# A change to a kernel

A Trainium2 kernel in raw Bass. Each change is traced through the code before it is run; then its result is given, and at the end why.

## The inputs

From the reference program:

~~~python
kernel_name = 'mk_xattn_ffn_d1_seqx_r4_6e8ebe'
~~~

The reference program's inputs, by name, type and shape:

~~~text
x: float32 [32, 128, 256]
ctx_1024: float32 [32, 128, 256]
L0_xattn_Wq: float32 [256, 256]
L0_xattn_Wk: float32 [256, 256]
L0_xattn_Wv: float32 [256, 256]
L0_xattn_Wo: float32 [256, 256]
L0_ffn_gate_w: float32 [256, 8]
L0_ffn_w1: float32 [8, 256, 1024]
L0_ffn_w2: float32 [8, 1024, 256]
~~~

## The kernel

This version passes the check below. Parts that the changes do not touch are left out, as marked.

~~~python
import math
from contextlib import ExitStack
import concourse.bass as bass
import numpy as np
from concourse import mybir
F32, F16 = mybir.dt.float32, mybir.dt.float16
I32, U32 = mybir.dt.int32, mybir.dt.uint32
ACT, ALU, AX = mybir.ActivationFunctionType, mybir.AluOpType, mybir.AxisListType
def key_block_counts(batch_blocks):
    seq, block = 512, 64
    nb = seq // block
    total = nb * nb
# ... lines 13 to 35 left out
def build(nc, x, ctxt, wq, wk, wv, wo, gate_w, w1, w2, out):
    B, S, E = x.shape
    P = 128
# ... lines 39 to 41 left out
    H = E // D
    HH = H // 2
    BLK = 64
    NX = gate_w.shape[1]
    F = w1.shape[2]
    FC = F // P
    T = B * S
    G4 = 4
# ... lines 50 to 53 left out
    LCOL = NX * TCOL
    EPS = 1e-5
    VW = D + 1
    counts = key_block_counts(S // BLK)
    PIECE = F
# ... lines 59 to 66 left out
    with ctx:
# ... lines 68 to 71 left out
        WS = sb("expert_weights", [P, (NPIECE + 1) * 2 * PIECE], F16)
        WSF = WS[:, :].bitcast(F32)
# ... lines 74 to 77 left out
        def carve(n, dt):
            size = n * (4 if dt in (F32, I32, U32) else 2)
            a = region_at[0]
            region_at[0] += size // 4
            assert region_at[0] <= 8192
            v = R[:, a:region_at[0]]
            return v if dt == F32 else v.bitcast(dt)
# ... lines 85 to 113 left out
        mv = sb("bn_mv", [P, 2, G4, 2], F32)
        sd = sb("std", [P, 2, G4], F32)
        rstd = sb("rstd", [P, 2, G4], F32)
# ... lines 117 to 128 left out
        def sems(*names):
            tag = next(phases)
            return [ctx.enter_context(nc.semaphore(f"{tag}_{n}")) for n in names]
# ... lines 132 to 147 left out
        (weights_in, gate_in, ctx_in, x_in, absmax_done, gmax_done, chain, scales_done, ident_set, ident_done,
         weights_T, weights_hi, weights_split, consts_done, gate_hi) = sems(
            "weights_in", "gate_in", "ctx_in", "x_in", "absmax_done", "gmax_done", "chain", "scales_done",
            "ident_set", "ident_done", "weights_T", "weights_hi", "weights_split", "consts_done", "gate_hi")
        with nc.Block() as block:
            @block.sync
            def _(sp):
                for n, w in enumerate((wq, wk, wv, wo)):
                    sp.dma_start(wst[:, n], w.rearrange("(c p) n -> p c n", p=P)).then_inc(weights_in, 16)
                sp.dma_start(gst, gate_w.rearrange("(c p) n -> p c n", p=P)).then_inc(gate_in, 16)
                for q in range(4):
                    b0, b1 = q * B // 4, (q + 1) * B // 4
                    sp.dma_start(ctx_all[:, b0 * E:b1 * E].rearrange("p (b e) -> p b e", e=E), ctxt[b0:b1].rearrange("b s e -> s b e")).then_inc(ctx_in, 16)
                for q in range(4):
                    b0, b1 = q * B // 4, (q + 1) * B // 4
                    sp.dma_start(xres[:, b0:b1], x[b0:b1].rearrange("b s e -> s b e")).then_inc(x_in, 16)
                sp.wait_ge(x_in, 64)
# ... lines 165 to 180 left out
            def _(dve):
# ... lines 182 to 186 left out
                nc.vector.tensor_reduce(absmax[:, 0:4], wst.rearrange("p w c n -> p w (c n)"), AX.X, ALU.max,
                                        apply_absolute_value=True).then_inc(absmax_done, 1)
                dve.wait_ge(gate_in, 16)
                nc.vector.tensor_reduce(absmax[:, WG:WG + 1], gst, AX.XY, ALU.max,
                                        apply_absolute_value=True).then_inc(absmax_done, 1)
                dve.wait_ge(ctx_in, 64)
                nc.vector.tensor_reduce(absmax[:, CTX:CTX + 1], ctx_all, AX.X, ALU.max,
                                        apply_absolute_value=True).then_inc(absmax_done, 1)
# ... lines 195 to 203 left out
                nc.vector.tensor_scalar(gT[:, 0], gst, sc[:, WG:WG + 1], None, ALU.mult).then_inc(gate_hi, 1)
                dve.wait_ge(gate_hi, 1)
                nc.vector.scalar_tensor_tensor(gT[:, 1], gst, sc[:, WG:WG + 1], gT[:, 0], ALU.mult, ALU.subtract)\
                    .then_inc(weights_split, 1)
                for n in range(4):
                    dve.wait_ge(weights_hi, n + 1)
                    nc.vector.scalar_tensor_tensor(
                        WT[:, 1, n].rearrange("p c n -> p (c n)"), psb[n][:, :], sc[:, n:n + 1],
                        WT[:, 0, n].rearrange("p c n -> p (c n)"), ALU.mult, ALU.subtract).then_inc(weights_split, 1)
# ... lines 213 to 224 left out
            def _(act):
                act.wait_ge(scales_done, 1)
                for n in range(4):
                    act.wait_ge(weights_T, n + 1)
                    nc.scalar.activation(WT[:, 0, n].rearrange("p c n -> p (c n)"), psb[n][:, :], ACT.Copy,
                                         scale=sc[:, n:n + 1]).then_inc(weights_hi, 1)
        region_at[0] = aux_at[0] = 0
        xh = [carve(G4 * E, F32).rearrange("p (b e) -> p b e", b=G4) for _ in range(2)]
        cst = carve(G4 * E, F32).rearrange("p (b e) -> p b e", b=G4)
# ... lines 234 to 241 stand in the diff
         c_copied, w_ld0, w_ld1, amx_done, w_absmax, w_gmax, wchain) = sems(
            "mv_done", "sd_done", "rstd_done", "xh_done", "x_T", "c_T", "x_hi", "x_split",
            "c_hi", "c_split", "q_mm", "k_mm", "v_mm", "q_hi", "k_hi", "v_hi", "q_split", "k_split", "v_split",
            "st_q", "st_k", "st_v", "ones_set", "bn_done", "c_copied", "w_ld0", "w_ld1", "amx_done",
            "w_absmax", "w_gmax", "wchain")
        w_ld = [w_ld0, w_ld1]
        class Group:
            def __init__(self, i, o):
                self.i, self.o = i, o
                self.g = i * 2 + o
                self.par = o % 2
                self.turn = i + o // 2
            def next(self, d):
                return Group(self.i, self.o + d)
            def exists(self):
                return not isinstance(self.g, int) or 0 <= self.g < NG
            def row(self, b):
                if isinstance(self.g, int):
                    return xres[:, self.g * G4 + b, :]
                return xres[:, bass.ds(self.g * G4 + b, 1), :].rearrange("p a e -> p (a e)")
        def groups(eng, body, drain=0):
# ... lines 263 to 269 left out
        with nc.Block() as block:
            @block.sync
            def _(sp):
                def weight(w, m, gr):
                    sp.dma_start(
                        WSF[:, bass.ds((m * NX + gr.g) * CH + PIECE, CH)].rearrange("p (c n) -> p c n", n=w.shape[2]),
                        w[bass.ds(gr.g, 1)].rearrange("a (c p) n -> p (a c) n", p=P)).then_inc(w_ld[gr.par], 16)
# ... lines 277 to 282 stand in the diff
                            sp.wait_ge(ready, g + 1)
                            for s in range(2):
                                for c in range(EC):
                                    sp.dma_start(qkd[bass.ds(g, 1), s ^ w, :, c, w]
                                                 .rearrange("a d h m -> (a h) d m"), qk[:, w, s, c]).then_inc(st_sem, 16)
                    if nx.exists():
                        sp.wait_ge(c_T, nx.g + 1)
                        weight(w2, 1, nx)
                    if gr.exists():
                        sp.wait_ge(v_split, g + 1)
                        sp.dma_start(vd[bass.ds(g * G4, G4)].rearrange("b p n -> p b n"),
                                     vS.rearrange("p b s h v -> p b (s h v)")).then_inc(st_v, 16)
                groups(sp, body)
                sp.wait_ge(st_q, 16 * 4 * NG)
                sp.wait_ge(st_k, 16 * 4 * NG)
                sp.wait_ge(st_v, 16 * NG)
            @block.vector
            def _(dve):
                nc.vector.memset(vS[:, :, 0, :, D:VW], 1.0)
                nc.vector.memset(vS[:, :, 1, :, D:VW], 0.0).then_inc(ones_set, 1)
                def body(gr):
                    nx, g = gr.next(1), gr.g
                    if nx.exists():
                        for b in range(G4):
                            last = nc.vector.bn_stats(st[:, nx.par, b, :], nx.row(b))
# ... lines 308 to 310 left out
                        for b in range(G4):
                            last = nc.vector.bn_aggr(mv[:, nx.par, b, :], st[:, nx.par, b, :])
                        last.then_inc(mv_done, 1)
                        dve.wait_ge(sd_done, nx.g + 1)
                        nc.vector.reciprocal(rstd[:, nx.par, :], sd[:, nx.par, :]).then_inc(rstd_done, 1)
# ... lines 316 to 318 left out
                        for b in range(G4):
                            last = nc.vector.tensor_scalar(xh[nx.par][:, b, :], nx.row(b), mv[:, nx.par, b, 0:1],
                                                           rstd[:, nx.par, b:b + 1], ALU.subtract, ALU.mult)
                        last.then_inc(xh_done, 1)
                    if gr.exists():
                        for w, (hi, split, k) in enumerate(((q_hi, q_split, 2.0 ** -21), (k_hi, k_split, 2.0 ** -25))):
                            dve.wait_ge(hi, g + 1)
                            for c in range(EC):
                                last = nc.vector.scalar_tensor_tensor(qk[:, w, 1, c], psb[4 + 2 * w + c][:, :], k,
                                                                      qk[:, w, 0, c], ALU.mult, ALU.subtract)
                            last.then_inc(split, 1)
                    if nx.exists():
                        dve.wait_ge(x_hi, nx.g + 1)
                        for c in range(EC):
                            last = nc.vector.tensor_tensor(inT[:, nx.par, 0, 1, c], psb[c][:, :],
                                                           inT[:, nx.par, 0, 0, c], ALU.subtract)
                        last.then_inc(x_split, 1)
                        dve.wait_ge(c_hi, nx.g + 1)
                        for c in range(EC):
                            last = nc.vector.scalar_tensor_tensor(inT[:, nx.par, 1, 1, c], psb[2 + c][:, :],
                                                                  sc[:, CTX:CTX + 1], inT[:, nx.par, 1, 0, c],
# ... lines 340 to 350 stand in the diff
                                vS[:, b, 1, :, 0:D],
# ... lines 352 to 357 stand in the diff
                    .then_inc(w_absmax, 1)
                dve.wait_ge(w_gmax, 1)
                link = pow2_scales(dve, W1, W2 + 1, wchain, None)
                link(nc.vector.tensor_scalar(s_pre[:, :], pw[:, W1:W1 + 1], 2.0 ** -25, None, ALU.mult))
                link(nc.vector.tensor_scalar(s_hid[:, :], sc[:, W1:W1 + 1], 2.0 ** -8, None, ALU.mult))
                link(nc.vector.tensor_tensor(s_out[:, :], pw[:, W1:W1 + 1], pw[:, W2:W2 + 1], ALU.mult))
                link(nc.vector.tensor_scalar(s_out[:, :], s_out[:, :], 2.0 ** -20, None, ALU.mult))
# ... lines 365 to 368 left out
            def _(pool):
                def body(gr):
                    nx = gr.next(1)
                    if nx.exists():
                        if nx.o >= 1:
                            pool.wait_ge(c_T, nx.g)
                        nc.gpsimd.tensor_copy(cst.rearrange("p b e -> p (b e)"),
                                              ctx_all[:, bass.ds(nx.g * (G4 * E), G4 * E)]).then_inc(c_copied, 1)
                groups(pool, body)
                pool.wait_ge(w_absmax, 1)
                nc.gpsimd.partition_all_reduce(gmax[:, W1:W2 + 1], absmax[:, W1:W2 + 1], P, bass.bass_isa.ReduceOp.max)\
                    .then_inc(w_gmax, 1)
            @block.scalar
            def _(act):
                def body(gr):
                    nx, g = gr.next(1), gr.g
                    if nx.exists():
                        act.wait_ge(mv_done, nx.g + 1)
                        nc.scalar.activation(sd[:, nx.par, :], mv[:, nx.par, :, 1], ACT.Sqrt, bias=eps1[:, :],
                                             scale=2.0 ** -22).then_inc(sd_done, 1)
# ... lines 389 to 397 left out
                    if nx.exists():
# ... lines 399 to 407 left out
                        for c in range(EC):
                            last = nc.scalar.activation(inT[:, nx.par, 1, 0, c], psb[2 + c][:, :], ACT.Copy,
                                                        scale=sc[:, CTX:CTX + 1])
# ... lines 411 to 425 left out
            def _(pe):
# ... lines 427 to 433 left out
                def body(gr):
                    nx, g = gr.next(1), gr.g
                    if gr.exists():
                        pe.wait_ge(x_split, g + 1)
                        if gr.o >= 1:
                            pe.wait_ge(v_split, g)
                        project(4, WQ, inT[:, gr.par, 0]).then_inc(q_mm, 1)
                        pe.wait_ge(c_split, g + 1)
                        if gr.o >= 1:
                            pe.wait_ge(k_split, g)
                        project(6, WK, inT[:, gr.par, 1]).then_inc(k_mm, 1)
                    if nx.exists():
                        pe.wait_ge(xh_done, nx.g + 1)
                        for c in range(EC):
                            for b in range(G4):
                                last = nc.tensor.transpose(psb[c][:, b * P:(b + 1) * P],
                                                           xh[nx.par][:, b, c * P:(c + 1) * P], identf[:, :])
                        last.then_inc(x_T, 1)
                        pe.wait_ge(c_copied, nx.g + 1)
                        for c in range(EC):
                            for b in range(G4):
                                last = nc.tensor.transpose(psb[2 + c][:, b * P:(b + 1) * P],
                                                           cst[:, b, c * P:(c + 1) * P], identf[:, :])
                        last.then_inc(c_T, 1)
                    if gr.exists():
                        pe.wait_ge(q_split, g + 1)
                        for b in range(G4):
                            terms = [(a, s, c) for a, s in ((0, 0), (0, 1), (1, 0)) for c in range(EC)]
                            for n, (a, s, c) in enumerate(terms):
                                last = nc.tensor.matmul(psb[4 + b // 2][:, (b % 2) * E:(b % 2 + 1) * E],
                                                        inT[:, gr.par, 1, s, c, b * P:(b + 1) * P], WT[:, a, WV, c, :],
                                                        start=(n == 0), stop=(n == len(terms) - 1))
                        last.then_inc(v_mm, 1)
# ... lines 467 to 470 left out
        QK = [carve(2 * HH * P, F16).rearrange("p (w h n) -> p w h n", w=2, h=HH) for _ in range(4)]
        prob = [carve(UW, F32) for _ in range(2)]
        ph = carve(2 * 2 * UW, F16).rearrange("p (u s n) -> p u s n", u=2, s=2)
        VA = [beside(2 * 2 * H * VW, F16).rearrange("p (s k n) -> p s k n", s=2, k=2) for _ in range(2)]
# ... lines 475 to 483 left out
        (ld_s0, ld_s1, ld_s2, ld_s3, ld_v0, ld_v1, zeroed, sel_set, sel_done, scores, max_done, negm_done, m_T, m_copied, scoresT,
         exp_done, p_hi, p_split, pv_done, normed, o_T, o_hi, o_split, o_proj, x1_done, dchain, weighed,
         wp_hi, wp_split) = sems(
# ... lines 487 to 505 left out
            def exists(self):
                return not isinstance(self.u, int) or 0 <= self.u < NU
# ... lines 508 to 515 left out
        def batches(eng, body):
            for j in range(2):
                body(j, 0, j, True)
            with eng.Fori(1, B // 2) as i:
                for j in range(2):
                    body(i * 2 + j, i, j, False)
        with nc.Block() as block:
            @block.sync
            def _(sp):
                sp.wait_ge(zeroed, 6)
                def stacks(un):
                    g, t = un.i + un.o // TU, (un.o // 2 % G4) * S
                    src = qkd[bass.ds(g, 1), :, :, un.h, :, :, t:t + S]
                    for w in range(2):
                        sp.dma_start(QK[un.r][0:D, w], src[:, w, :, w].rearrange("a d h n -> (a d) h n"))\
                            .then_inc(ld_s[un.r], 16)
                    sp.dma_start(QK[un.r][D:3 * D].rearrange("p w h n -> p (w h) n"),
                                 src.rearrange("a s d w h n -> (a s d) (w h) n")).then_inc(ld_s[un.r], 16)
                def values(un):
                    for kb in range(2):
                        sp.dma_start(VA[un.j][kb * BLK:(kb + 1) * BLK, :, kb],
                                     vd[bass.ds(un.b, 1), kb * BLK:(kb + 1) * BLK, :]
                                     .rearrange("a p (s n) -> (a p) s n", s=2)).then_inc(ld_v[un.j], 16)
                def body(un):
                    nxt = un.next(3)
                    if nxt.exists():
                        if un.o >= 1:
                            sp.wait_ge(scoresT, un.u * 2)
                        stacks(nxt)
                    if un.h == 0 and un.exists():
                        if un.o >= 4:
                            sp.wait_ge(pv_done, un.b * 2 - 2)
                        values(un)
                for o in range(2):
                    stacks(Unit(0, o))
# ... lines 551 to 557 stand in the diff
                pool.wait_ge(sel_set, 2)
                for s in range(2):
                    for kb in range(2):
# ... lines 561 to 567 left out
                def body(un):
                    pr, done = un.next(-1), un.next(-3)
                    if done.exists():
                        pool.wait_ge(weighed, done.u + 1)
                        if done.o >= 4:
                            pool.wait_ge(o_T, done.b - 1)
                        t = otmp.rearrange("p (h k d) -> p h k d", h=HH, k=2)
                        o = ob[:, done.j, done.h * HH * D:(done.h + 1) * HH * D].rearrange("p (h d) -> p h d", d=D)
                        nc.gpsimd.tensor_tensor(o, t[:, :, 0, :], t[:, :, 1, :], ALU.add).then_inc(normed, 1)
                    if pr.exists():
                        pool.wait_ge(p_hi, pr.u + 1)
                        nc.gpsimd.tensor_tensor(ph[:, pr.h, 1], prob[pr.h], ph[:, pr.h, 0], ALU.subtract)\
                            .then_inc(p_split, 1)
# ... lines 581 to 586 stand in the diff
                    r = rec[:, h, :].rearrange("p (h k) -> p h k", k=2)
                    t = otmp.rearrange("p (h k d) -> p h k d", h=HH, k=2)
                    if step == 0:
                        dve.wait_ge(pv_done, u + 1)
                        nc.vector.reciprocal(r, po[:, :, :, D]).then_inc(dchain, 1)
                    elif step == 1:
                        dve.wait_ge(dchain, u * 2 + 1)
                        nc.vector.tensor_tensor(r, r, wcoef[:, :].unsqueeze(1).broadcast_to([P, HH, 2]), ALU.mult)\
                            .then_inc(dchain, 1)
                    else:
# ... lines 597 to 599 left out
                        nc.vector.tensor_tensor(t, po[:, :, :, 0:D], r.unsqueeze(3).broadcast_to([P, HH, 2, D]),
                                                ALU.mult).then_inc(weighed, 1)
                def weights_lo(un):
                    dve.wait_ge(wp_hi, un.u + 1)
                    nc.vector.scalar_tensor_tensor(
                        WS[:, bass.ds(un.b * (2 * PIECE) + (PIECE + un.h * HPC), HPC)],
                        WSF[:, bass.ds(un.b * PIECE + (PIECE + un.h * HPC), HPC)], wsc[:, bass.ds(un.b, 1)],
                        WS[:, bass.ds(un.b * (2 * PIECE) + un.h * HPC, HPC)], ALU.mult, ALU.subtract)\
                        .then_inc(wp_split, 1)
                def maximum(un, n):
                    dve.wait_ge(scores, un.u * 2 + (n + 1))
                    nc.vector.tensor_reduce(mxu[:, un.h, n * HH:(n + 1) * HH],
                                            psb[S0 + n][:, :].rearrange("p (g k) -> p g k", k=BLK), AX.X, ALU.max)\
                        .then_inc(max_done, 1)
                def body(un):
                    nx, done = un.next(1), un.next(-3)
# ... lines 616 to 651 left out
                    if un.h == 0 and ob_of.exists():
                        dve.wait_ge(o_hi, ob_of.b + 1)
                        nc.vector.tensor_tensor(oT[:, 1].rearrange("p c n -> p (c n)"), psb[OT][:, 0:E],
                                                oT[:, 0].rearrange("p c n -> p (c n)"), ALU.subtract).then_inc(o_split, 1)
                units(dve, body)
            @block.scalar
            def _(act):
                act.wait_ge(sel_done, 1)
                def exps(un, n):
# ... lines 661 to 664 left out
                    nc.scalar.activation(prob[h][:, n * 512:(n + 1) * 512], psb[ST0 + n][:, :], ACT.Exp,
                                         bias=pbias[:, :], scale=s_attn[:, :]).then_inc(exp_done, 1)
                def body(un):
                    pr = un.next(-1)
                    if pr.exists():
                        exps(pr, 0)
                    if un.exists():
                        u, h = un.u, un.h
                        act.wait_ge(m_T, u + 1)
                        if un.o >= 2:
                            act.wait_ge(scoresT, u * 2 - 2)
                        nc.scalar.activation(mT[0:4 * HH, h, :], psb[MI][0:4 * HH, 0:P // 2].bitcast(F16),
                                             ACT.Copy).then_inc(m_copied, 1)
                    if pr.exists():
                        exps(pr, 1)
                        act.wait_ge(exp_done, pr.u * 2 + 2)
                        if pr.o >= 2:
                            act.wait_ge(pv_done, pr.u - 1)
                        nc.scalar.activation(ph[:, pr.h, 0], prob[pr.h], ACT.Copy).then_inc(p_hi, 1)
                    if un.exists():
                        if un.o >= 2:
                            act.wait_ge(wp_split, un.b * 2 - 1)
                        nc.scalar.activation(WS[:, bass.ds(un.b * (2 * PIECE) + un.h * HPC, HPC)],
                                             WSF[:, bass.ds(un.b * PIECE + (PIECE + un.h * HPC), HPC)], ACT.Copy,
                                             scale=wsc[:, bass.ds(un.b, 1)]).then_inc(wp_hi, 1)
                units(act, body)
            @block.tensor
            def _(pe):
                pe.wait_ge(sel_done, 1)
                def body(un):
                    nx, done = un.next(1), un.next(-2)
                    if nx.exists():
                        pe.wait_ge(ld_s[nx.r], nx.turn * 48 + 48)
# ... lines 698 to 725 left out
                    if done.exists():
                        if done.h == 0:
                            pe.wait_ge(ld_v[done.j], done.turn * 32 + 32)
                        if done.o >= 2:
                            pe.wait_ge(weighed, done.u - 1)
                        pe.wait_ge(p_split, done.u + 1)
# ... lines 732 to 759 left out
        xn = [carve(G4 * E, F32).rearrange("p (b e) -> p b e", b=G4) for _ in range(2)]
        xrow = [carve(G4 * 2 * E, F16).rearrange("p (b s e) -> p b s e", b=G4, s=2) for _ in range(2)]
        xT2 = carve(G4 * 2 * E, F16).rearrange("p (b s c n) -> p b s c n", b=G4, s=2, c=EC)
# ... lines 763 to 765 left out
        (bn2, mv2, sd2, rstd2, xn_done, xr_hi, xr_split, xr_T, xr_cp, lg_mm, lg_cp, mx_done, ix_done, top_done,
         st0, st1) = sems("bn2", "mv2", "sd2", "rstd2", "xn_done", "xr_hi", "xr_split", "xr_T", "xr_cp", "lg_mm",
                          "lg_cp", "mx_done", "ix_done", "top_done", "st0", "st1")
        st_ = [st0, st1]
        with nc.Block() as block:
            @block.vector
            def _(dve):
                def body(gr):
                    nx, done = gr.next(1), gr.next(-1)
                    if nx.exists():
                        for b in range(G4):
                            last = nc.vector.bn_stats(st[:, nx.par, b, :], nx.row(b))
                        last.then_inc(bn2, 1)
                        dve.wait_ge(bn2, nx.g + 1)
                        dve.sem_inc(passed_dve, 1)
# ... lines 781 to 786 stand in the diff
                        nc.vector.tensor_copy(lg[:, j].rearrange("p b n -> p (b n)"), psb[4][:, 0:G4 * NX])\
                            .then_inc(lg_cp, 1)
                        dve.wait_ge(lg_cp, g + 1)
                        dve.sem_inc(passed_dve, 1)
                        for b in range(G4):
                            last = nc.vector.max(mx8[:, j, b, :], lg[:, j, b, :])
                        last.then_inc(mx_done, 1)
                        dve.wait_ge(mx_done, g + 1)
                        dve.sem_inc(passed_dve, 1)
# ... lines 796 to 812 stand in the diff
                        nc.vector.tensor_copy(IX[:, bass.ds(g * G4, G4), :], ix8[:, j, :, 0:2]).then_inc(top_done, 1)
                groups(dve, body, drain=1)
            @block.gpsimd
            def _(pool):
                def body(gr):
                    nx = gr.next(1)
                    if nx.exists():
                        pool.wait_ge(xr_hi, nx.g + 1)
                        nc.gpsimd.tensor_tensor(xrow[nx.par][:, :, 1, :], xn[nx.par], xrow[nx.par][:, :, 0, :],
                                                ALU.subtract).then_inc(xr_split, 1)
                groups(pool, body)
            @block.scalar
            def _(act):
                def body(gr):
                    nx, g = gr.next(1), gr.g
                    if nx.exists():
                        act.wait_ge(mv2, nx.g + 1)
                        nc.scalar.activation(sd[:, nx.par, :], mv[:, nx.par, :, 1], ACT.Sqrt, bias=eps1[:, :],
                                             scale=2.0 ** -22).then_inc(sd2, 1)
                        act.wait_ge(xn_done, nx.g + 1)
                        if nx.o >= 2:
                            act.wait_ge(lg_mm, nx.g - 1)
                            act.wait_ge(st_[nx.par], nx.turn * 16)
                        nc.scalar.activation(xrow[nx.par][:, :, 0, :], xn[nx.par], ACT.Copy).then_inc(xr_hi, 1)
                    if gr.exists():
                        act.wait_ge(xr_T, g + 1)
                        if gr.o >= 1:
                            act.wait_ge(lg_mm, g)
                        for n in range(2):
                            last = nc.scalar.activation(xT2[:, 2 * n:2 * n + 2].rearrange("p b s c n -> p (b s c n)"),
                                                        psb[n][:, :].bitcast(F16), ACT.Copy)
                        last.then_inc(xr_cp, 1)
                groups(act, body)
            @block.tensor
            def _(pe):
                def body(gr):
                    if not gr.exists():
                        return
                    g, j = gr.g, gr.par
                    pe.wait_ge(xr_split, g + 1)
                    if gr.o >= 1:
                        pe.wait_ge(xr_cp, g)
                    for b in range(G4):
                        bank = psb[b // 2][:, :].bitcast(F16).rearrange("p (b s c n) -> p b s c n", b=2, s=2, c=EC)
                        for s in range(2):
                            for c in range(EC):
                                last = nc.tensor.transpose(bank[:, b % 2, s, c, :], xrow[j][:, b, s, c * P:(c + 1) * P],
                                                           identh[:, :])
                    last.then_inc(xr_T, 1)
                    pe.wait_ge(xr_cp, g + 1)
                    if gr.o >= 1:
                        pe.wait_ge(lg_cp, g)
                    for b in range(G4):
                        terms = [(a, s, c) for a, s in ((0, 0), (0, 1), (1, 0)) for c in range(EC)]
                        for n, (a, s, c) in enumerate(terms):
                            last = nc.tensor.matmul(psb[4][:, b * NX:(b + 1) * NX], xT2[:, b, s, c, :], gT[:, a, c, :],
                                                    start=(n == 0), stop=(n == len(terms) - 1))
                    last.then_inc(lg_mm, 1)
                groups(pe, body)
            @block.sync
            def _(sp):
                def body(gr):
                    if gr.exists():
                        sp.wait_ge(xr_split, gr.g + 1)
                        sp.dma_start(xs[bass.ds(gr.g * (G4 * S), G4 * S), :].rearrange("(b p) n -> p b n", p=P),
                                     xrow[gr.par].rearrange("p b s e -> p b (s e)")).then_inc(st_[gr.par], 16)
                groups(sp, body)
                for j in range(2):
                    sp.wait_ge(st_[j], 16 * NG // 2)
        region_at[0] = 0
        upper = carve(P, F16)
        ones = carve(P, F16)
        zeros = carve(P, F16)
        iot = carve(LCOL, F16)
        iob = carve(B, F32)
# ... lines 888 to 893 stand in the diff
        cex = carve(B * NX, F16)
        rsel = carve(2 * B * NX, F32).rearrange("p (k b n) -> p k b n", k=2, b=B)
        rk = carve(2 * B, F32)
# ... lines 897 to 906 left out
        iotile = carve(NT, F32)
        cmp_ = carve(NT * NX, F32).rearrange("p (t n) -> p t n", n=NX)
        cmp2 = carve(NT * NX, F32).rearrange("p (t n) -> p t n", n=NX)
# ... lines 910 to 918 stand in the diff
                nc.gpsimd.iota(iota_i[:, :], [[1, LCOL]], base=0, channel_multiplier=0).then_inc(io_set, 1)
                pool.wait_ge(io_set, 1)
                nc.gpsimd.tensor_copy(iot, iota_i[:, :]).then_inc(io_set, 1)
                nc.gpsimd.tensor_copy(iotile, iota_i[:, 0:NT]).then_inc(io_set, 1)
                pool.wait_ge(io_set, 3)
                nc.gpsimd.iota(iota_i[:, 0:B], [[256, B]], base=0, channel_multiplier=0).then_inc(io_set, 1)
                nc.gpsimd.iota(iota_i[:, B:B + 2], [[1, 2]], base=1, channel_multiplier=2).then_inc(io_set, 1)
                pool.wait_ge(io_set, 5)
                nc.gpsimd.tensor_copy(iob, iota_i[:, 0:B]).then_inc(io_set, 1)
                nc.gpsimd.tensor_copy(pval, iota_i[:, B:B + 2]).then_inc(io_set, 1)
                nc.gpsimd.memset(ones, 1.0).then_inc(io_set, 1)
                nc.gpsimd.memset(zeros, 0.0).then_inc(io_set, 1)
                nc.gpsimd.memset(upper, 1.0).then_inc(io_set, 1)
                pool.wait_ge(io_set, 10)
                nc.gpsimd.affine_select(out=upper, in_=upper, compare_op=ALU.is_ge, fill=0.0, base=-1,
                                        pattern=[[1, P]], channel_multiplier=-1).then_inc(io_done, 1)
            @block.vector
            def _(dve):
                n = [0]
                def link(ins):
                    n[0] += 1
                    ins.then_inc(rchain, 1)
                    dve.wait_ge(rchain, n[0])
                link(nc.vector.tensor_tensor(ew[:, 0, :], MX[:, :, 1], MX[:, :, 0], ALU.subtract))
                dve.wait_ge(io_done, 1)
                for k in range(2):
                    link(nc.vector.tensor_tensor(oh[:, k], iota8.unsqueeze(1).broadcast_to([P, B, NX]),
                                                 IX[:, :, k].unsqueeze(2).broadcast_to([P, B, NX]), ALU.is_equal))
# ... lines 947 to 953 left out
                nc.vector.tensor_tensor(cex, cum, Mh, ALU.subtract).then_inc(c_mm, 1)
                dve.wait_ge(exped, 1)
                link(nc.vector.tensor_scalar(ew[:, 0, :], ew[:, 1, :], 1.0, None, ALU.add))
                link(nc.vector.reciprocal(ew[:, 0, :], ew[:, 0, :]))
                link(nc.vector.tensor_scalar(coef[:, :, 0], ew[:, 0, :], s_out[:, :], None, ALU.mult))
                link(nc.vector.tensor_tensor(coef[:, :, 1], coef[:, :, 0], ew[:, 1, :], ALU.mult))
                dve.wait_ge(rank_mm, 1)
                for k in range(2):
                    link(nc.vector.tensor_tensor(rsel[:, k].rearrange("p b n -> p (b n)"), psb[0][:, 0:B * NX], ohf[k], ALU.mult))
                    link(nc.vector.tensor_reduce(rk[:, k * B:(k + 1) * B], rsel[:, k], AX.X, ALU.add))
# ... lines 964 to 968 left out
                for k in range(2):
                    link(nc.vector.scalar_tensor_tensor(cc[:, k], IX[:, :, k], float(TCOL), cc[:, k], ALU.mult, ALU.add))
                def body(b, i, j, first):
                    if not first:
                        dve.wait_ge(list_mm, b - 1)
                    for k in range(2):
# ... lines 975 to 982 stand in the diff
                link(nc.vector.tensor_scalar(ntf, psb[1][:, 0:NX], float(SLOTS - 1), None, ALU.add))
                link(nc.vector.tensor_copy(nti, ntf))
                link(nc.vector.tensor_scalar(nti, nti, int(math.log2(SLOTS)), None, ALU.logical_shift_right))
# ... lines 986 to 989 left out
                link(nc.vector.tensor_tensor(cmp2, cmp_, ntf.unsqueeze(1).broadcast_to([P, NT, NX]), ALU.mult))
                link(nc.vector.tensor_reduce(et, cmp_, AX.X, ALU.add))
                link(nc.vector.tensor_reduce(jt, cmp2, AX.X, ALU.add))
                link(nc.vector.tensor_tensor(jt, iotile, jt, ALU.subtract))
                link(nc.vector.tensor_scalar(jt, jt, float(SLOTS // P), None, ALU.mult))
                link(nc.vector.scalar_tensor_tensor(jt, et, float(TCOL), jt, ALU.mult, ALU.add))
# ... lines 996 to 999 left out
                dve.wait_ge(list_mm, B + 1)
                link(nc.vector.tensor_scalar(val, psb[2][:, 0:LCOL], -1.0, None, ALU.add))
                link(nc.vector.tensor_scalar(isneg, val, 0.0, float(4 * T), ALU.is_lt, ALU.mult))
# ... lines 1003 to 1005 left out
                nc.vector.memset(listT[:, LCOL:LCOL + 2, 0], 0)
                link(nc.vector.memset(listT[:, LCOL:LCOL + 2, 1], 4 * T))
            @block.scalar
# ... lines 1009 to 1014 stand in the diff
                nc.tensor.matmul(psb[0][:, 0:B * NX], upper, Mh, start=True, stop=False)
                nc.tensor.matmul(psb[0][:, 0:B * NX], ones, cex, start=False, stop=True)
                nc.tensor.matmul(psb[1][:, 0:NX], ones, cex[:, (B - 1) * NX:B * NX], start=True, stop=False)
# ... lines 1018 to 1023 stand in the diff
                            last = nc.tensor.matmul(psb[2][:, 0:LCOL], lsR[:, 2 * j + k, a], lsT[:, 2 * j + k],
                                                    start=(first and j == 0 and k == 0 and a == 0), stop=False)
                    last.then_inc(list_mm, 1)
                batches(pe, body)
                nc.tensor.matmul(psb[2][:, 0:LCOL], zeros, lsT[:, 0], start=False, stop=True).then_inc(list_mm, 1)
        region_at[0] = 0
        hid = carve(2 * 2 * FC * SLOTS, F16).rearrange("p (u s f n) -> p u s f n", u=2, s=2, f=FC)
        gel = carve(2 * 512, F32).rearrange("p (u n) -> p u n", u=2)
        xT = carve(2 * 4 * SLOTS, F16).rearrange("p (u a n) -> p u a n", u=2, a=4)
        SH = SLOTS // P
        aux_at[0] = 0
        xg = [beside(SH * 2 * E, F16).rearrange("p (h n) -> p h n", h=SH) for _ in range(3)]
        ysb = [beside(SH * E, F32).rearrange("p (h n) -> p h n", h=SH) for _ in range(3)]
        (g_idx, g0, g1, g2, t_T, t_cp, h_mm, gel_done, h_hi, h_split, y_mm, y_cp, sc0, sc1, sc2) = sems(
# ... lines 1038 to 1040 left out
        W2_AT = NX * EC * 2 * PIECE
        FH = PIECE // E
# ... lines 1043 to 1046 left out
        class Tile:
            def __init__(self, i, o):
                self.i, self.o = i, o
                self.t = i * TP + o
                self.par, self.buf = o % 2, o % 3
# ... lines 1052 to 1062 left out
        with nc.Block() as block:
# ... lines 1064 to 1090 left out
                def body(tile):
                    fetch(tile)
                    if at_least(tile, 2):
                        scatter(tile.next(-2))
# ... lines 1095 to 1140 left out
                def body(tile):
                    rows_T(tile)
                    if at_least(tile, 1):
                        before = tile.next(-1)
                        output(before, expert(before))
                    hidden(tile, expert(tile))
# ... lines 1147 to 1150 left out
                def body(tile):
                    act.wait_ge(t_T, tile.t + 1)
                    if at_least(tile, 2):
                        act.wait_ge(h_mm, tile.t * NQ - NQ)
                    nc.scalar.activation(xT[:, tile.par].rearrange("p a n -> p (a n)"), psb[6][:, :].bitcast(F16), ACT.Copy)\
                        .then_inc(t_cp, 1)
                    for q in range(NQ):
                        act.wait_ge(h_mm, tile.t * NQ + (q + 1))
                        if at_least(tile, 1) or q >= 2:
                            act.wait_ge(h_split, tile.t * NQ + (q - 1))
                        nc.scalar.activation(gel[:, q % 2], psb[q][:, :], ACT.Gelu, bias=zero1[:, :], scale=s_pre[:, :])\
                            .then_inc(gel_done, 1)
                tiles(act, body)
            @block.vector
            def _(dve):
# ... lines 1166 to 1171 left out
                def body(tile):
                    if at_least(tile, 1):
                        y_copy(tile.next(-1))
                    for q in range(NQ):
                        dve.wait_ge(gel_done, tile.t * NQ + (q + 1))
                        hi = hid[:, tile.par, 0, 2 * q:2 * q + 2, :].rearrange("p f n -> p (f n)")
                        lo = hid[:, tile.par, 1, 2 * q:2 * q + 2, :].rearrange("p f n -> p (f n)")
                        nc.vector.tensor_scalar(hi, gel[:, q % 2], s_hid[:, :], None, ALU.mult).then_inc(h_hi, 1)
                        dve.wait_ge(h_hi, tile.t * NQ + (q + 1))
                        nc.vector.scalar_tensor_tensor(lo, gel[:, q % 2], s_hid[:, :], hi, ALU.mult, ALU.subtract)\
                            .then_inc(h_split, 1)
# ... lines 1183 to 1188 left out
        ysems = sems(*[f"y_ld{n}" for n in range(NC8)])
        c_one, c_done, out_st = sems("c_one", "c_done", "out_st")
        with nc.Block() as block:
            @block.sync
            def _(sp):
# ... lines 1194 to 1197 left out
                for n in range(NC8):
                    sp.wait_ge(c_done, BB * (n + 1))
                    sp.dma_start(out[n * BB:(n + 1) * BB].rearrange("b s e -> s b e"), obuf[:, n * BB:(n + 1) * BB])\
                        .then_inc(out_st, 16)
                sp.wait_ge(out_st, 16 * NC8)
# ... lines 1203 to 1231 left out
~~~

## The check

Each version is built for the chip and then run in the instruction-level simulator with its race detector on. The run must end, and the outputs must be finite and agree with the reference within bounds. A version can fail by a data race, a semaphore race, a deadlock, NaN or inf, wrong values, a read of memory that it has not written, or a refusal by the build. The simulator fills memory that was never written with NaN and refuses most reads of bytes that still belong to an earlier tile. The race detector takes semaphore waits and drains, with what follows from them, as order. Queue order serves between TensorE's matmuls and transposes, except in the row-tile case below; on another engine it does not order a compute instruction's write after an earlier compute instruction's read, whatever the distance. It also counts as data races, when nothing orders them, two engines on one PSUM bank and 32-partition quadrant, reads included; two matmuls from different row tiles of one tiling mode into one bank and quadrant; and two Pool instructions in which different Q7 cores both read or both write the same 16 partitions, the cores being counted from each operand's start partition. A wait on an engine's compute instruction covers its earlier compute instructions. Most reads of SBUF or PSUM bytes last written under another tensor's name are refused, padding included.

## Change 1, to the kernel above

~~~diff
--- before.py
+++ after.py
@@ -234,8 +234,8 @@
         inT = carve(2 * 2 * 2 * EC * 512, F16).rearrange("p (u w s c n) -> p u w s c n", u=2, w=2, s=2, c=EC)
         qk = beside(2 * 2 * EC * 512, F16).rearrange("p (w s c n) -> p w s c n", w=2, s=2, c=EC)
         vS = beside(G4 * 2 * H * VW, F16).rearrange("p (b s h v) -> p b s h v", b=G4, s=2, h=H)
+        CH = 2 * PIECE
         amx = carve(2 * NX, F32)
-        CH = 2 * PIECE
         assert 2 * NX == 2 * NG and G4 * E == PIECE
         (mv_done, sd_done, rstd_done, xh_done, x_T, c_T, x_hi, x_split, c_hi, c_split,
          q_mm, k_mm, v_mm, q_hi, k_hi, v_hi, q_split, k_split, v_split, st_q, st_k, st_v, ones_set, bn_done,
@@ -277,6 +277,8 @@
                 def body(gr):
                     nx, g = gr.next(1), gr.g
                     if nx.exists():
+                        if gr.o >= 1:
+                            sp.wait_ge(amx_done, g)
                         weight(w1, 0, nx)
                     if gr.exists():
                         for w, ready, st_sem in ((0, q_split, st_q), (1, k_split, st_k)):
@@ -340,11 +342,6 @@
                                                                   ALU.mult, ALU.subtract)
                         last.then_inc(c_split, 1)
                     if gr.exists():
-                        dve.wait_ge(w_ld[gr.par], gr.turn * 32 + 32)
-                        nc.vector.tensor_reduce(
-                            amx.rearrange("p (m n) -> p m n", m=2)[:, :, bass.ds(g, 1)],
-                            WSF[:, PIECE:].rearrange("p (m c) -> p m c", m=2)[:, :, bass.ds(g * CH, CH)],
-                            AX.X, ALU.max, apply_absolute_value=True).then_inc(amx_done, 1)
                         dve.wait_ge(v_hi, g + 1)
                         for b in range(G4):
                             last = nc.vector.scalar_tensor_tensor(
@@ -352,6 +349,11 @@
                                 psb[4 + b // 2][:, (b % 2) * E:(b % 2 + 1) * E].rearrange("p (h d) -> p h d", h=H),
                                 2.0 ** -23, vS[:, b, 0, :, 0:D], ALU.mult, ALU.subtract)
                         last.then_inc(v_split, 1)
+                        dve.wait_ge(w_ld[gr.par], gr.turn * 32 + 32)
+                        nc.vector.tensor_reduce(
+                            amx.rearrange("p (m n) -> p m n", m=2)[:, :, bass.ds(g, 1)],
+                            WSF[:, PIECE:].rearrange("p (m c) -> p m c", m=2)[:, :, bass.ds(g * CH, CH)],
+                            AX.X, ALU.max, apply_absolute_value=True).then_inc(amx_done, 1)
                 groups(dve, body)
                 dve.wait_ge(amx_done, NG)
                 nc.vector.tensor_reduce(absmax[:, W1:W2 + 1], amx.rearrange("p (m n) -> p m n", m=2), AX.X, ALU.max)\
@@ -551,7 +553,7 @@
                 units(sp, body)
             @block.gpsimd
             def _(pool):
-                for m in QK + VA:
+                for m in VA:
                     nc.gpsimd.memset(m, 0.0).then_inc(zeroed, 1)
                 nc.gpsimd.memset(mT, 0.0).then_inc(sel_set, 1)
                 nc.gpsimd.memset(sel, 0.0).then_inc(sel_set, 1)
@@ -581,6 +583,8 @@
                 units(pool, body)
             @block.vector
             def _(dve):
+                for m in QK:
+                    nc.vector.memset(m, 0.0).then_inc(zeroed, 1)
                 def norm(un, step):
                     u, h = un.u, un.h
                     po = psb[PO + h][:, 0:HH * 2 * VW].rearrange("p (h k v) -> p h k v", h=HH, k=2)
@@ -781,6 +785,16 @@
                         for b in range(G4):
                             last = nc.vector.bn_aggr(mv[:, nx.par, b, :], st[:, nx.par, b, :])
                         last.then_inc(mv2, 1)
+                    if nx.exists():
+                        dve.wait_ge(sd2, nx.g + 1)
+                        nc.vector.reciprocal(rstd[:, nx.par, :], sd[:, nx.par, :]).then_inc(rstd2, 1)
+                        dve.wait_ge(rstd2, nx.g + 1)
+                        if nx.o >= 2:
+                            dve.wait_ge(xr_split, nx.g - 1)
+                        for b in range(G4):
+                            last = nc.vector.tensor_scalar(xn[nx.par][:, b, :], nx.row(b), mv[:, nx.par, b, 0:1],
+                                                           rstd[:, nx.par, b:b + 1], ALU.subtract, ALU.mult)
+                        last.then_inc(xn_done, 1)
                     if done.exists():
                         j, g = done.par, done.g
                         dve.wait_ge(lg_mm, g + 1)
@@ -796,17 +810,6 @@
                         for b in range(G4):
                             last = nc.vector.max_index(ix8[:, j, b, :], mx8[:, j, b, :], lg[:, j, b, :])
                         last.then_inc(ix_done, 1)
-                    if nx.exists():
-                        dve.wait_ge(sd2, nx.g + 1)
-                        nc.vector.reciprocal(rstd[:, nx.par, :], sd[:, nx.par, :]).then_inc(rstd2, 1)
-                        dve.wait_ge(rstd2, nx.g + 1)
-                        if nx.o >= 2:
-                            dve.wait_ge(xr_split, nx.g - 1)
-                        for b in range(G4):
-                            last = nc.vector.tensor_scalar(xn[nx.par][:, b, :], nx.row(b), mv[:, nx.par, b, 0:1],
-                                                           rstd[:, nx.par, b:b + 1], ALU.subtract, ALU.mult)
-                        last.then_inc(xn_done, 1)
-                    if done.exists():
                         dve.wait_ge(ix_done, g + 1)
                         dve.sem_inc(passed_dve, 1)
                         nc.vector.tensor_copy(MX[:, bass.ds(g * G4, G4), :], mx8[:, j, :, 0:2])
@@ -888,6 +891,7 @@
         pval = carve(2, F32)
         lsT = carve(4 * LCOL, F16).rearrange("p (s n) -> p s n", s=4)
         lsR = carve(4 * 2 * P, F16).rearrange("p (s a n) -> p s a n", s=4, a=2)
+        rowhot = carve(4 * P, F16).rearrange("p (s n) -> p s n", s=4)
         oh = carve(2 * B * NX, F32).rearrange("p (k b n) -> p k b n", k=2, b=B)
         Mh = carve(B * NX, F16)
         cum = carve(B * NX, F32)
@@ -910,9 +914,9 @@
         et = carve(NT, F32)
         jt = carve(NT, F32)
         iota8 = iot[:, 0:NX]
-        (io_set, io_done, tri_set, tri_done, rchain, c_mm, rank_mm, list_set, list_mm, exped, pchain, zd) = sems(
+        (io_set, io_done, tri_set, tri_done, rchain, c_mm, rank_mm, list_set, list_mm, exped, row_set, row_scaled) = sems(
             "io_set", "io_done", "tri_set", "tri_done", "rchain", "c_mm", "rank_mm", "list_set", "list_mm",
-            "exped", "pchain", "zd")
+            "exped", "row_set", "row_scaled")
         with nc.Block() as block:
             @block.gpsimd
             def _(pool):
@@ -975,8 +979,8 @@
                         s = 2 * j + k
                         r = rr[:, k, bass.ds(b, 1)]
                         c = cc[:, k, bass.ds(b, 1)]
-                        nc.vector.tensor_scalar(lsR[:, s, 0], iot[:, 0:P], r, pval[:, k:k + 1], ALU.is_equal, ALU.mult)
-                        nc.vector.tensor_scalar(lsR[:, s, 1], iot[:, 0:P], r, iob[:, bass.ds(b, 1)], ALU.is_equal, ALU.mult)
+                        last = nc.vector.tensor_scalar(rowhot[:, s], iot[:, 0:P], r, None, ALU.is_equal)
+                        last.then_inc(row_set, 1)
                         last = nc.vector.tensor_scalar(lsT[:, s], iot, c, None, ALU.is_equal)
                     last.then_inc(list_set, 1)
                 batches(dve, body)
@@ -1009,6 +1013,16 @@
             def _(act):
                 act.wait_ge(rchain, 1)
                 nc.scalar.activation(ew[:, 1, :], ew[:, 0, :], ACT.Exp, bias=zero1[:, :], scale=s_gate[:, :]).then_inc(exped, 1)
+                def body(b, i, j, first):
+                    for k in range(2):
+                        s = 2 * j + k
+                        act.wait_ge(row_set, b * 2 + (k + 1))
+                        if not first and k == 0:
+                            act.wait_ge(list_mm, b - 1)
+                        nc.scalar.activation(lsR[:, s, 0], rowhot[:, s], ACT.Copy, scale=pval[:, k:k + 1])
+                        last = nc.scalar.activation(lsR[:, s, 1], rowhot[:, s], ACT.Copy, scale=iob[:, bass.ds(b, 1)])
+                    last.then_inc(row_scaled, 1)
+                batches(act, body)
             @block.tensor
             def _(pe):
                 pe.wait_ge(c_mm, 1)
@@ -1018,6 +1032,7 @@
                 nc.tensor.matmul(psb[1][:, 0:NX], ones, Mh[:, (B - 1) * NX:B * NX], start=False, stop=True)\
                     .then_inc(rank_mm, 1)
                 def body(b, i, j, first):
+                    pe.wait_ge(row_scaled, b + 1)
                     pe.wait_ge(list_set, b + 1)
                     for k in range(2):
                         for a in range(2):
~~~

### Trace

1. The hunks in order.
- H1: `CH` is assigned before `amx`.
- H2: SP waits `amx_done >= g` before `weight(w1, 0, nx)` when `gr.o >= 1`.
- H3/H4: the DVE reduction into `amx` moves behind the `v_split` increment.
- H5/H6: the memsets of the four `QK` tiles move from Pool to DVE; both engines increment `zeroed`.
- H7/H8: in the routing block, `rstd`/`xn` of `nx` move ahead of the `done` work on DVE.
- H9: `rowhot` is carved, [P, 4, 128] F16, 256 words per partition.
- H10: semaphores `pchain`, `zd` become `row_set`, `row_scaled`.
- H11: DVE writes `rowhot` and no longer `lsR`.
- H12: ACT scales `rowhot` into `lsR`.
- H13: PE also waits `row_scaled`.

2. H1. `amx = carve(2 * NX, F32)` does not use `CH`, and `CH` makes no carve. Every offset stays.

3. H2 to H4, semaphore `w_ld`. Each group adds 32 to `w_ld[par]`, and DVE waits `gr.turn * 32 + 32`. Can the loads of group g+2 fill the count of group g? For group 2, SP is in the body with g=1 and nx.g=2, parity 0. It first waits `amx_done >= 1`. That increment is on the reduction of group 0, which stands behind DVE's wait `w_ld[0] >= 32`. For group 3, the body with g=2 waits `amx_done >= 2`, so group 1's wait on `w_ld[1]` is over. In a middle trip, g=5 loads group 6 after reductions 0 to 4, and group 4 was the last user of that parity. The body with o=0 loads group 1, the first user of parity 1, so it needs no wait. `weight(w2, 1, nx)` comes later in the same SP program. The count is never ambiguous.

4. Does the new SP wait close a cycle? SP body g needs the end of DVE body g-1. That end needs both loads of g-1, issued in SP body g-2, and `v_hi` of g-1. It also needs `x_hi` and `c_hi` of group g, from PE transposes in body g-1 fed by DVE `xh_done` and Pool `c_copied`. Buffer waits on `qk` or `vS` can only concern stores of earlier groups, issued by SP body g-2, or of g-1, issued in SP body g-1. That body holds back only for `c_T` of group g, which the same PE body delivers after its q and k products, so nothing points to SP body g. At the end, DVE waits `amx_done >= NG`, which NG reductions supply.

5. Who relied on `v_split` covering the reduction? The reduction writes only `amx` and reads only the weights in `WSF`. PE takes `v_split` for banks 4 and 5, and SP for `vS`; both are written or read before the increment as before. Each expert's weights have their own place `(m * NX + gr.g) * CH + PIECE`, so no load overwrites what a late reduction reads. `w_absmax` still follows the wait for all reductions.

6. H5/H6. `zeroed` now gets 2 from Pool (`for m in VA`) and 4 from DVE (`for m in QK`). Could `sp.wait_ge(zeroed, 6)` pass on different sets of increments? The total is exactly 6, so all six are required. `QK` is zeroed before SP's first `stacks`, and PE reads only after `ld_s`, which follows SP's wait. A DVE memset to SBUF F16 views is legal. DVE's own first use in the block waits `scores`, long after. Pool's remaining memsets write `mT` and `sel`, other bytes. Lines 561 to 567 are left out; no printed line waits on `zeroed` with another value.

7. H7/H8, progress. In body g DVE now waits `sd2 >= nx.g + 1` ahead of the `done` work. ACT produces it at the head of its body g, after its body g-1, which ends on `xr_T` and `lg_mm >= g-1`. `lg_mm` of group g-2 needs `lg_cp` of group g-3, copied in DVE body g-2. `xr_T` of group g-1 needs `xr_split` of that group, whose `xn` came from DVE body g-2, and Pool. In PE, body g-1 follows the logits of group g-2, which again need only DVE body g-2. No edge reaches the `done` work now placed later in body g.

8. ACT's `xr_hi` of nx waits `lg_mm >= nx.g - 1`, group g-1. PE body g-1 needs `lg_cp` of group g-2, copied in DVE body g-1. DVE body g does not wait for this `xr_hi`; its `xr_split >= nx.g - 1` asks for Pool's work on nx-2 only. The order holds in the first bodies, where `done` does not exist, and in the last, where `nx` does not.

9. Same-engine hazards after that move. `xn[nx.par]` is overwritten after `xr_split` of nx-2, which follows `xr_hi` of nx-2. `mv` and `rstd` have two parities, and between a read and the overwrite two bodies on stands the wait on `bn2` of the next body, a later DVE instruction that covers the read. `max_index` reads `lg` and `mx8`; `dve.wait_ge(ix_done, g + 1)` now follows directly in the same `if`, with `g` and `j` bound from `done`. The `sem_inc(passed_dve, 1)` sequence keeps its number and order.

10. H9, space. Growth is 1 KiB per partition; several carves are left out, so no total can be formed. Later phases reset `region_at[0] = 0`.

11. H10. Twelve names replace twelve. No printed line uses `pchain` or `zd`; left-out lines cannot be judged.

12. H11/H12, the first batches. b=0: DVE writes `rowhot` slots 0 and 1, raising `row_set` to 1 and 2. ACT waits 1 then 2, by `b * 2 + (k + 1)`. b=1 uses slots 2 and 3 with 3 and 4. b=2 reuses slots 0 and 1: DVE waits `list_mm >= 1`, the completion of PE batch 0. PE batch 0 had waited `row_scaled >= 1`, so ACT's reads of slots 0 and 1 are finished. At b=B-1 the wait is `list_mm >= B-2`, batch B-3 with the same parity.

13. `lsR` reuse. ACT waits `list_mm >= b-1` at k=0 before either write, so PE's reads of batch b-2 are over; k=1 follows on the same program. `row_scaled` goes up once per batch, on the last ACTIVATE of k=1, and covers the earlier three. PE needs `b + 1` on both semaphores. `list_set` is still on the k=1 write of `lsT`.

14. New operands on ACT. `pval` and `iob` are written by Pool before `io_set` reaches 10; the following `affine_select` raises `io_done`, DVE waits for it before the row work, and ACT inherits this through `row_set`. Both scales are F32 `[P, 1]` operands, which the Trainium skill's ScalarE page allows ("ScalarE: Activation LUTs"). `rowhot` is wholly written, 128 columns per slot, before being read.

15. Values. A one-hot 1.0 times `pval` gives whole numbers up to 256. Times `iob` it gives multiples of 256, which fp16 holds exactly at these sizes. The `a` index keeps its meaning, 0 for `pval` and 1 for `iob`. Exp precedes the batch loop on ACT and waits only `rchain >= 1`, so DVE's `exped` wait is met.

16. Weighing. No printed line yields a fault. The riskiest new access is ACT's read of `rowhot` against DVE's overwrite two batches later; it is closed by `pe.wait_ge(row_scaled, b + 1)` together with DVE's `list_mm` wait. The moved reduction is covered by `sp.wait_ge(amx_done, g)`. What remains open is only in left-out lines. The forecast is a pass.

Verdict before the run: it passes the check (chance of passing: 90 in 100).

### Result

The version passed the check.

## Why change 1 passed

A near version failed with a semaphore race:

~~~text
SemaphoreRace: SP (I-189) increments semaphore 142:B_w_ld0 from 32 to 48 and is not ordered after DVE (I-463)'s wait for it >= 32, which can be met by SP (I-171) (incremented it to 16), SP (I-173) (incremented it to 32) and also by SP (I-173) (incremented it to 32) and this update: on hardware the wait may pass after either.
~~~

From that version to this one:

~~~diff
--- before.py
+++ after.py
@@ -278,4 +278,6 @@
                     nx, g = gr.next(1), gr.g
                     if nx.exists():
+                        if gr.o >= 1:
+                            sp.wait_ge(amx_done, g)
                         weight(w1, 0, nx)
                     if gr.exists():
~~~

The fragile place is the count on `w_ld[gr.par]`. Each group adds 32, and groups 0 and 2 share `w_ld0`.

Before the change, the reduction with its wait `dve.wait_ge(w_ld[gr.par], gr.turn * 32 + 32)` stood ahead of `v_split`. SP's `sp.wait_ge(v_split, g + 1)` in body 0 therefore put DVE's wait for group 0 before SP's load of group 2 in body 1. The change moves the reduction behind the `v_split` increment, so that order is lost.

The near version lacks only `sp.wait_ge(amx_done, g)` under `if gr.o >= 1`. Its message says SP (I-189) takes `w_ld0` from 32 to 48 unordered after DVE (I-463)'s wait for 32. I-189 is likely the `weight(w1, 0, nx)` load of group 2. I-171 and I-173 are likely group 0's two loads.

With the added line, body 1 waits `amx_done >= 1`. Only group 0's reduction, behind that very wait, can supply this.

The rule behind the message: an increment that a wait did not count must be ordered after that wait or after the increments that the wait counted. The DMA skill page gives the chip side: engines finish independently, so two DMAs in flight on one semaphore can fill the count before the first has landed. That stale read was not run here.

The trace in hindsight. The forecast was right. Step 3 decided it: `amx_done >= 1` stands behind DVE's wait for 32 on `w_ld[0]`, and g=5 waits for reductions 0 to 4 before loading group 6. Step 5 asked what `v_split` had covered but did not say that it had also ordered SP's next load.

One clause of step 4 is too narrow. SP body g-1 does not hold back "only for `c_T`": it also waits for `amx_done >= g-1` and for `q_split`, `k_split` and `v_split` of group g-1. The first comes from an earlier DVE body and the others from DVE body g-1 ahead of its reduction, so the conclusion of step 4 stands. Step 3 leans on the left-out body of `groups` for which trips have `o` at 0. Step 10 formed no space total, and step 11 left unseen uses of the old semaphore names open. The pass settles the space and the names, and that steps 4, 7 and 8 missed no deadlock in the simulator.

To carry over. When a consumer's wait on a shared DMA semaphore is moved behind the signal that the loader waits for, check that another wait still orders the next increment of that semaphore after the consumer's wait or after the increments that it counts.
